# A change to a kernel

A Trainium2 kernel in raw Bass. Each change is traced through the code before it is run; then its result is given, and at the end why.

## The inputs

From the reference program:

~~~python
kernel_name = 'mk_decoder_postln_d1_seqx_r4_cb35d7'
~~~

The reference program's inputs, by name, type and shape:

~~~text
x: float32 [4, 1024, 256]
ctx_1024: float32 [4, 64, 256]
L0_attn_W_in: float32 [512, 256]
L0_attn_conv_w: float32 [256, 1, 5]
L0_attn_conv_b: float32 [256]
L0_attn_a_param: float32 [256]
L0_attn_W_out: float32 [256, 256]
L0_attn_ln_w: float32 [256]
L0_attn_ln_b: float32 [256]
L0_xattn_Wq: float32 [256, 256]
L0_xattn_Wk: float32 [256, 256]
L0_xattn_Wv: float32 [256, 256]
L0_xattn_gru_wih: float32 [768, 256]
L0_xattn_gru_whh: float32 [768, 256]
L0_xattn_gru_bih: float32 [768]
L0_xattn_gru_bhh: float32 [768]
L0_xattn_slot_norm_w: float32 [256]
L0_xattn_input_norm_w: float32 [256]
L0_ffn_gate_w: float32 [8, 256]
L0_ffn_expert_w: float32 [8, 256, 256]
~~~

## The kernel

This version passes the check below. Parts that the changes do not touch are left out, as marked.

~~~python
from contextlib import ExitStack
import concourse.bass as bass
from concourse import mybir
ALU = mybir.AluOpType
ACT = mybir.ActivationFunctionType
F32 = mybir.dt.float32
F32R = mybir.dt.float32r
I32 = mybir.dt.int32
AX_X = mybir.AxisListType.X
P = 128
BANK = 512
EPS_LN = 1e-5
# ... lines 13 to 18 left out
def decoder_layer(nc, x, xT, ctxT, vecs, w_inT, w_outT, wq, wkT, wvT, wihT, whhT, gateT, expertT,
# ... lines 20 to 55 left out
    with root:
# ... lines 57 to 125 left out
        score_mm, topped, exped, inverted = sem("score_mm"), sem("topped"), sem("exped"), sem("inverted")
        stack_hi, stack_lo, d_mm, d_ln, d_rd = sem("stack_hi"), sem("stack_lo"), sem("d_mm"), sem("d_ln"), sem("d_rd")
        attn_done, at_hi, at_lo = sem("attn_done"), sem("at_hi"), sem("at_lo")
# ... lines 129 to 167 left out
        sc = sb4("sc", [P, T])
# ... lines 169 to 189 left out
        PAIRS = ITERS * 2
        QU = 2 * U
        NB = 2 * J
        LAST = PAIRS - 1
# ... lines 194 to 337 left out
        with nc.Block() as block:
# ... lines 339 to 433 left out
            def _(act):
# ... lines 435 to 737 left out
                for k in range(1, LAST):
                    later = k + 2 < PAIRS
# ... lines 740 to 751 left out
                    if later:
                        squares(k, 0)
                    r_gate(k, 3)
                    if later:
# ... lines 756 to 762 left out
                    if later:
                        squares(k, 1)
                    r_gate(k, 5)
                    if later:
# ... lines 767 to 773 left out
                    if later:
                        squares(k, 2)
                    r_gate(k, 7)
                    if later:
                        ss_high(k + 2, 2)
                    n_gate(k, 7)
                    if not later:
                        act.wait_ge(d_mm, PAIRS)
                        act.wait_ge(at_lo, 2 * PAIRS)
# ... lines 783 to 852 left out
            def _(pool):
# ... lines 854 to 990 left out
                for k in range(1, LAST):
                    later = k + 2 < PAIRS
# ... lines 993 to 997 left out
                    for m in range(3):
                        difference(k, 2 * m + 2)
                        if later:
# ... lines 1001 to 1003 left out
                        if later:
# ... lines 1005 to 1023 left out
            def _(pe):
# ... lines 1025 to 1261 left out
                def unit(k, q, between=None):
# ... lines 1263 to 1281 left out
                    if q % U == 0:
                        pe.wait_ge(at_lo, 2 * k + h + 1)
# ... lines 1284 to 1427 left out
            def _(dve):
# ... lines 1429 to 1522 left out
                    dve.wait_ge(rstd_done, 1)
                    dve.wait_ge(score_mm, J)
                    dve.tensor_tensor_reduce(pair_banks(sc), psum[:, MB:MB + J, :], pair_banks(inv), scale=1.0,
                                             scalar=-3.0e38, op0=ALU.mult, op1=ALU.max,
                                             accum_out=small[:, 0:1]).then_inc(topped, 1)
                    dve.wait_ge(topped, 1)
                    dve.tensor_scalar(small[:, 1:2], small[:, 0:1], -1.0, None, ALU.mult).then_inc(topped, 1)
                def first_weights():
                    dve.wait_ge(exped, 1)
                    dve.reciprocal(small[:, 3:4], small[:, 2:3]).then_inc(inverted, 1)
                    dve.wait_ge(inverted, 1)
                    dve.tensor_scalar(stack_f[:], sc[:], small[:, 3:4], None, ALU.mult).then_inc(stack_lo, 1)
                def first_attention(h):
                    if h == 0:
                        dve.wait_ge(d_rd, 1)
                        dve.wait_ge(stack_lo, 1)
                        dve.tensor_tensor(sc[:], stack_f[:], inv[:], ALU.mult).then_inc(attn_done, 1)
                        dve.wait_ge(attn_done, 1)
                    mine, other = half(h), half(1 - h)
                    dve.tensor_copy(at[h][mine, :], sc[mine, :]).then_inc(at_hi, 1)
                    dve.wait_ge(at_hi, h + 1)
                    dve.tensor_tensor(at[h][other, :], sc[mine, :], at[h][mine, :].bitcast(F32),
                                      ALU.subtract).then_inc(at_lo, 1)
                for h in range(2):
                    mine, other = half(h), half(1 - h)
                    dve.memset(ones_h[mine, mine].bitcast(F32), 1.0).then_inc(consts_set, 1)
                    dve.memset(ones_h[mine, other].bitcast(F32), 0.0).then_inc(consts_set, 1)
                dve.wait_ge(vec_in, 16)
                add_biases()
                dve.wait_ge(consts_set, 14)
                hidden_parts()
                taps(0, 0)
                taps(0, 1)
                scan(0, 0)
                scan(0, 1)
                taps(1, 0)
                dve.wait_ge(consts_in, 80)
                residual(0)
                tap_step(1, 1, 0)
                offsets(0)
                for i in range(1, TAPS):
                    tap_step(1, 1, i)
                second(0)
                scan(1, 0)
                scan(1, 1)
                taps(2, 0)
                residual(1)
                tap_step(2, 1, 0)
                offsets(1)
                for i in range(1, TAPS):
                    tap_step(2, 1, i)
                second(1)
                scan(2, 0)
                scan(2, 1)
                taps(3, 0)
                offsets(2)
                residual(2)
                tap_step(3, 1, 0)
                offsets(3)
                for i in range(1, TAPS):
                    tap_step(3, 1, i)
                second(2)
                scan(3, 0)
                scan(3, 1)
                offsets(4)
                diagonal(0)
                diagonal(1)
                residual(3)
                offsets(5)
                second(3, 0, 1)
                first_tops()
                first_weights()
                second(3, 1, 2)
                first_attention(0)
                offsets(6)
                first_attention(1)
                def ss_low(f, m):
                    n = NB * (f - 2) + m
                    dve.wait_ge(ss_hi, n + 1)
                    dve.tensor_tensor(ssp[1][:, n % 2, :], square_sum(f, m), ssp[0][:, n % 2, :].bitcast(F32),
# ... lines 1603 to 1608 stand in the diff
                                             accum_out=small[:, 0:1]).then_inc(topped, 1)
                    dve.wait_ge(topped, 2 * f + 1)
                    dve.tensor_scalar(small[:, 1:2], small[:, 0:1], -1.0, None, ALU.mult).then_inc(topped, 1)
                def weights(f):
                    dve.wait_ge(exped, f + 1)
                    dve.reciprocal(small[:, 3:4], small[:, 2:3]).then_inc(inverted, 1)
                    dve.wait_ge(inverted, f + 1)
                    dve.tensor_scalar(stack[0][:], sc[:], small[:, 3:4], None, ALU.mult).then_inc(stack_hi, 1)
                    dve.wait_ge(stack_hi, f)
                    dve.scalar_tensor_tensor(out=stack[1][:], in0=sc[:], scalar=small[:, 3:4],
                                             in1=stack[0][:].bitcast(F32), op0=ALU.mult,
                                             op1=ALU.subtract).then_inc(stack_lo, 1)
                def attention(f):
                    dve.wait_ge(d_rd, f + 1)
                    dve.scalar_tensor_tensor(out=sc[:], in0=sc[:], scalar=small[:, 3:4], in1=inv[:],
                                             op0=ALU.mult, op1=ALU.mult).then_inc(attn_done, 1)
                    dve.wait_ge(attn_done, f + 1)
                def spread_attention(f, h):
                    n = 2 * f + h
                    a = at[n % 3]
                    mine, other = half(h), half(1 - h)
                    if n > 2:
                        dve.wait_ge(z_mm, U * (n - 2))
                    dve.tensor_copy(a[mine, :], sc[mine, :]).then_inc(at_hi, 1)
                    dve.wait_ge(at_hi, n + 1)
                    dve.tensor_tensor(a[other, :], sc[mine, :], a[mine, :].bitcast(F32),
                                      ALU.subtract).then_inc(at_lo, 1)
                def hidden_part(k, q):
                    c, u = q % C, QU * k + q
                    dve.wait_ge(r_act, u + 1)
                    dve.wait_ge(hn_mm, u + 1)
                    dve.scalar_tensor_tensor(out=X(u), in0=psum[:, HN_B, :], scalar=col(c, V_BHH + 2), in1=X(u),
                                             op0=ALU.add, op1=ALU.mult).then_inc(t_dve, 1)
                def input_part(k, q):
                    u = QU * k + q
                    dve.wait_ge(t_dve, u + 1)
                    dve.wait_ge(xn_mm, u + 1)
                    dve.tensor_tensor(X(u), psum[:, XN_B, :], X(u), ALU.add).then_inc(t2_dve, 1)
                def candidate(k, q):
                    hidden_part(k, q)
                    input_part(k, q)
                def mix(k, q):
                    h, j, c = place(q)
                    u = QU * k + q
                    if k == LAST and q > 2:
                        dve.wait_ge(n_act, u + 1)
                        dve.tensor_tensor(DF(u), full[:, c, seq(k, h), blk(j)], X(u), ALU.subtract).then_inc(d_dve, 1)
                        dve.wait_ge(d_dve, q - 2)
                    else:
                        dve.wait_ge(d_pool, u + 1)
                    dve.wait_ge(z_act, u + 1)
                    if q == 0 and k < 2:
                        dve.wait_ge(x1_saved[k], 16 * NB)
                    dve.tensor_tensor(Z(u), Z(u), DF(u), ALU.mult).then_inc(e_dve, 1)
                    dve.wait_ge(e_dve, u + 1)
                    dve.tensor_tensor(full[:, c, seq(k, h), blk(j)], X(u), Z(u), ALU.add).then_inc(s_dve, 1)
                def high(k, m):
                    h, j = m // J, m % J
                    dve.wait_ge(s_dve, QU * k + C * (m + 1))
                    dve.tensor_copy(slots[0][:, :, seq(k, h), blk(j)],
                                    full[:, :, seq(k, h), blk(j)]).then_inc(s_hi, 1)
                def settle(k, q):
                    mix(k, q)
                    if q % C == C - 1 and k + 2 < PAIRS:
                        high(k, q // C)
                def gate_centre():
                    dve.wait_ge(g_mean, 1)
                    gm = psum[:, S_B, 0:E].rearrange("p (a n) -> p a n", a=1).broadcast_to([P, C, E])
                    dve.tensor_tensor(eyeg[:, :, P:P + E], eyeg[:, :, P:P + E], gm, ALU.subtract).then_inc(g_set, 1)
                def score(n):
                    dve.wait_ge(tile_mm, n + 1)
                    halves = psum[:, BANK_OF[n], 0:C * CW].rearrange("p (c w) -> p w c", c=C)[:, P:CW, :]
                    dve.reduce_sum(scs[:, n, :], halves, AX_X).then_inc(score_ev, 1)
                def choose(g):
                    t0, n = GROUPS[g]
                    link = Chain(dve, route, 7 * g)
                    points, r, v = scs[:, t0:t0 + n, 0:E], rt[:, 0:n, :], mx[:, 0, 0:n]
                    h1, c1 = hot(g), cum(g)
                    def each(a):
                        return a.rearrange("p (t n) -> p t n", n=1).broadcast_to([P, n, E])
# ... lines 1689 to 1765 left out
                    link(dve.scalar_tensor_tensor(out=left, in0=left, scalar=0.0, in1=a_full[:], op0=ALU.max,
                                                  op1=ALU.min))
                    link(dve.tensor_tensor(cnt, counts(NGRP - 1), region[:, 0:E], ALU.subtract))
                    link(dve.tensor_scalar(whole, cnt, float(P - 1), None, ALU.add))
                    link(dve.tensor_scalar(whole, whole, -P, None, ALU.bitwise_and))
                    link(dve.tensor_copy(tiles_e, whole))
                    link(dve.tensor_tensor(left, tiles_e, left, ALU.subtract))
                    link(dve.tensor_tensor_scan(out=ends, data0=ones_f[:, 0:E], data1=left, initial=0.0,
                                                op0=ALU.mult, op1=ALU.add))
                    link(dve.tensor_tensor(firsts, ends, tiles_e, ALU.subtract))
                    link(dve.tensor_scalar(bounds[:, 0, E:E + 1], region[:, E:E + 1], 0.0, None, ALU.add))
                    link(dve.tensor_scalar(bounds[:, 1, E:E + 1], region[:, E:E + 1], -float(P), None, ALU.add))
                    link(dve.tensor_tensor(bounds[:, 0, 0:E], region[:, 0:E], firsts, ALU.subtract))
                    link(dve.scalar_tensor_tensor(out=bounds[:, 1, 0:E], in0=cnt, scalar=-float(P), in1=region[:, 0:E],
                                                  op0=ALU.add, op1=ALU.add))
                    link(dve.tensor_tensor(rises, bounds[:, :, 1:E + 1], bounds[:, :, 0:E], ALU.subtract))
                def last_places(link):
                    both = [P, 2, NLAST, E]
                    link(dve.tensor_tensor(passed, by_tile(i_tile[:, 0:NLAST], NLAST), by_expert(ends, NLAST), ALU.is_ge))
                    link(dve.tensor_tensor(
                        climbs, passed.rearrange("p (a i) e -> p a i e", a=1).broadcast_to(both),
                        rises.rearrange("p a (i e) -> p a i e", i=1).broadcast_to(both), ALU.mult))
                    link(dve.reduce_sum(t_two, climbs, AX_X))
                    link(dve.scalar_tensor_tensor(out=t_row, in0=t_two[:, 0], scalar=bounds[:, 0, 0:1],
                                                  in1=i_tile[:, 0:NLAST], op0=ALU.add, op1=ALU.add))
                    link(dve.scalar_tensor_tensor(out=t_min, in0=t_two[:, 1], scalar=bounds[:, 1, 0:1], in1=t_row,
                                                  op0=ALU.add, op1=ALU.min))
                    dve.tensor_scalar(t_base, t_min, 1.0, None, ALU.add).then_inc(base_set, 1)
                    link(dve.reduce_sum(t_exp, passed, AX_X))
                    dve.tensor_scalar(t_off, t_exp, float(E - 1), float(D), ALU.min, ALU.mult).then_inc(more_set, 1)
                    link(dve.tensor_tensor(t_cnt, t_row, t_min, ALU.subtract))
                    link(dve.tensor_scalar(t_dup, t_cnt, i_col[:], float(SKIP), ALU.is_gt, ALU.mult))
                def statistics(i):
                    dve.wait_ge(y_mm, i + 1)
                    dve.bn_stats(st3[:, i % TG, :], expert_out(i)).then_inc(bn_done, 1)
                    dve.wait_ge(bn_done, i + 1)
                    dve.bn_aggr(mv3[:, i // TG % 2, i % TG, :], st3[:, i % TG, :]).then_inc(agg, 1)
                def ring_part(g, at_col):
                    s0 = TG * (g % 4)
                    return gat[:, s0:s0 + TG, at_col]
                def variance(p):
                    r, t = part(p)
                    g = min(p, NG - 1)
                    dve.wait_ge(agg, TG * g + t.stop)
                    dve.tensor_tensor(mv3[:, r, t, 1], mv3[:, r, t, 1], ring_part(g, D)[:, t],
                                      ALU.add).then_inc(var_done, 1)
                def out_index(g):
                    if g >= 4:
                        dve.wait_ge(out_saved[g % 4], 16 * TG * (g // 4))
                    dve.wait_ge(turn_ev, TG * (g + 1))
                    if g < NE:
                        dve.tensor_copy(oidx[:, g % 4, :], ring_part(g, D + 1).bitcast(I32)).then_inc(idx_done, 1)
                    else:
                        dve.tensor_tensor(oidx[:, g % 4, :], ring_part(g, D + 1).bitcast(I32),
                                          t_dup[:, TG * (g - NE):TG * (g - NE + 1)], ALU.add).then_inc(idx_done, 1)
                def offset(p):
                    r, t = part(p)
                    dve.wait_ge(rs_done, p + 1)
                    if p > 1:
                        dve.wait_ge(out_ready, TG * (min(p, NG - 1) - 1))
                    dve.scalar_tensor_tensor(out=nm3[:, r, t], in0=mv3[:, r, t, 0], scalar=-1.0,
                                             in1=rs3[:, r, t], op0=ALU.mult, op1=ALU.mult).then_inc(nm_done, 1)
                candidate(0, 0)
                diagonal(2)
                diagonal(3)
                lows(2)
                candidate(0, 1)
                settle(0, 0)
                lows(B - 1, 0, H2 // 2)
                candidate(0, 2)
                settle(0, 1)
                lows(B - 1, H2 // 2, H2)
                candidate(0, 3)
                settle(0, 2)
                tops(1)
                candidate(0, 4)
                weights(1)
                settle(0, 3)
                ss_low(2, 0)
                candidate(0, 5)
# ... lines 1846 to 1857 stand in the diff
                    candidate(k, 0)
                    settle(k - 1, QU - 1)
                    candidate(k, 1)
# ... lines 1861 to 1866 stand in the diff
                    settle(k, 2)
                    if later:
                        ss_low(k + 2, 0)
                    candidate(k, 4)
                    weights(k + 1)
                    settle(k, 3)
                    candidate(k, 5)
                    settle(k, 4)
# ... lines 1875 to 1892 stand in the diff
                score(2)
                settle(LAST - 1, QU - 1)
                score(3)
                hidden_part(LAST, 0)
                score(4)
                input_part(LAST, 0)
                score(5)
                score(6)
                settle(LAST, 0)
                score(7)
                hidden_part(LAST, 1)
                score(8)
                input_part(LAST, 1)
                choose(0)
                score(9)
                score(10)
                settle(LAST, 1)
                add_block(4)
                destinations(0)
                side(0)
                score(11)
                hidden_part(LAST, 2)
                score(12)
                input_part(LAST, 2)
                score(13)
                score(14)
                settle(LAST, 2)
                score(15)
                hidden_part(LAST, 3)
                score(16)
                input_part(LAST, 3)
                choose(1)
                score(17)
                score(18)
                settle(LAST, 3)
                add_block(5)
                destinations(1)
                side(1)
                score(19)
                hidden_part(LAST, 4)
                input_part(LAST, 4)
                score(20)
                score(21)
                settle(LAST, 4)
                score(22)
                score(23)
                choose(2)
                hidden_part(LAST, 5)
                input_part(LAST, 5)
                destinations(2)
                side(2)
                settle(LAST, 5)
                add_block(6)
                hidden_part(LAST, 6)
                input_part(LAST, 6)
                score(24)
                soon_table()
                score(25)
                settle(LAST, 6)
                add_half(0)
                score(26)
                hidden_part(LAST, 7)
                score(27)
                input_part(LAST, 7)
                choose(3)
                settle(LAST, 7)
                add_half(1)
                destinations(3)
                side(3)
                for n in range(28, 32):
                    score(n)
                choose(4)
                statistics(0)
                statistics(1)
                side(4)
                destinations(4)
                statistics(2)
                variance(0)
                out_index(0)
                link = Chain(dve, tab, 14)
# ... lines 1973 to 2038 left out
~~~

## The check

Each version is built for the chip and then run in the instruction-level simulator with its race detector on. The run must end, and the outputs must be finite and agree with the reference within bounds. A version can fail by a data race, a semaphore race, a deadlock, NaN or inf, wrong values, a read of memory that it has not written, or a refusal by the build. The simulator fills memory that was never written with NaN and refuses most reads of bytes that still belong to an earlier tile.

## Change 1, to the kernel above

~~~diff
--- before.py
+++ after.py
@@ -1603,6 +1603,7 @@
                                       ALU.subtract).then_inc(ss_lo, 1)
                 def tops(f):
                     dve.wait_ge(rstd_done, f + 1)
+                    dve.wait_ge(at_lo, 2 * f)
                     dve.wait_ge(score_mm, J * f + J)
                     dve.tensor_tensor_reduce(pair_banks(sc), psum[:, S_B:S_B + J, :], pair_banks(inv), scale=1.0,
                                              scalar=-3.0e38, op0=ALU.mult, op1=ALU.max,
@@ -1846,12 +1847,11 @@
                 settle(0, 4)
                 ss_low(2, 1)
                 candidate(0, 6)
+                settle(0, 5)
                 attention(1)
                 spread_attention(1, 0)
-                settle(0, 5)
                 candidate(0, 7)
                 settle(0, 6)
-                spread_attention(1, 1)
                 ss_low(2, 2)
                 for k in range(1, LAST):
                     later = k + 2 < PAIRS
@@ -1861,6 +1861,7 @@
                     settle(k, 0)
                     ss_low(k + 1, 3)
                     candidate(k, 2)
+                    spread_attention(k, 1)
                     settle(k, 1)
                     tops(k + 1)
                     candidate(k, 3)
@@ -1875,18 +1876,16 @@
                     if later:
                         ss_low(k + 2, 1)
                     candidate(k, 6)
+                    settle(k, 5)
                     attention(k + 1)
-                    spread_attention(k + 1, 0)
-                    settle(k, 5)
                     if not later:
                         gate_centre()
+                    spread_attention(k + 1, 0)
                     candidate(k, 7)
-                    if later:
-                        settle(k, 6)
-                    spread_attention(k + 1, 1)
                     if not later:
+                        spread_attention(LAST, 1)
                         score(0)
-                        settle(k, 6)
+                    settle(k, 6)
                     if later:
                         ss_low(k + 2, 2)
                 score(1)
~~~

### Trace

1. The hunks in order.
- Hunk 1: `tops(f)` gains `dve.wait_ge(at_lo, 2 * f)` before the reduce that writes `sc`.
- Hunk 2: in the prologue `settle(0, 5)` moves ahead of `attention(1)`, and `spread_attention(1, 1)` is removed. Touches `sc`, `at[0]`, `at_hi`, `at_lo`, `z_mm`.
- Hunk 3: `spread_attention(k, 1)` is added in the loop after `candidate(k, 2)`, before `settle(k, 1)` and `tops(k + 1)`.
- Hunk 4: `settle(k, 5)` moves ahead of `attention(k + 1)`. `gate_centre()` now precedes `spread_attention(k + 1, 0)`. The h = 1 spread stays only for `LAST`. `settle(k, 6)` becomes unconditional, after `score(0)`.

2. Counts of `at_lo` and `at_hi`. Each spread adds 1 to each. New DVE order: `first_attention(0)`, `first_attention(1)` give 2; spread(1,0) gives 3. Trip k = 1: spread(1,1) gives 4, spread(2,0) gives 5. Middle trip k: spread(k,1) has n = 2k+1 and gives 2k+2; spread(k+1,0) gives 2k+3. Last trip k = LAST-1: spread(LAST-1,1), spread(LAST,0), spread(LAST,1), ending at 2·LAST+2 = 2·PAIRS. That matches `act.wait_ge(at_lo, 2 * PAIRS)`. The order of n is unchanged, so `dve.wait_ge(at_hi, n + 1)` is still met by its own copy.

3. Can the new wait be met? `tops(1)` needs `at_lo` ≥ 2, given by `first_attention(1)` earlier on the same queue. `tops(k + 1)` needs 2k+2, given by spread(k,1) just before `settle(k, 1)`. Every value has exactly one increment, issued earlier in the DVE stream. No hang and no ambiguity here.

4. Does `sc` still hold pair k's attention when spread(k,1) reads it? The printed writers of `sc` are `attention(f)` and `tops(f)`. `attention(k)` runs in trip k-1, and the next printed write is `tops(k + 1)`, after spread(k,1). The exp between `topped` and `exped` is on ACT; its lines are left out, and `topped` only rises inside `tops(k + 1)`. The overwrite by `tops(k + 1)` against the spread's reads is closed by `dve.wait_ge(at_lo, 2 * f)`: the subtract carries increment 2k+2 and itself waited on the copy through `at_hi`.

5. Deadlock through PE? `unit` has `pe.wait_ge(at_lo, 2 * k + h + 1)` at `q % U == 0`. The DVE runs candidates q = 0..7 and `settle(k - 1, QU - 1)`, so QU = 8 and U = 4. Unit (k,4), h = 1, needs 2k+2, now produced after `candidate(k, 2)`. Before that point the DVE waits on `hn_mm` and `xn_mm` ≥ 8k+3 (unit q = 2), and `settle(k, 0)` on `z_act` ≥ 8k+1. All belong to units before q = 4. The DVE also waits in `ss_low(k + 1, 3)` on `ss_hi`; the position of its producers on PE and ACT is in lines left out. The DVE itself reaches `ss_low(k + 1, 3)` before `candidate(k, 2)`, and nothing printed puts it behind unit (k,4).

6. The slot wait in the spread: `dve.wait_ge(z_mm, U * (n - 2))`. For spread(k,1), n = 2k+1 and the value is 4(2k-1) = 8k-4. For k = 1: `at[0]`, `z_mm` ≥ 4, the units of n = 0 that last used `at[0]`. For k = 2: `at[2]`, `z_mm` ≥ 12. These are units of pair k-1, long finished. Spread(k+1,0) needs 8k, and spread(LAST,1) needs 8·LAST-4, unit (LAST-1,3). Both are met before `candidate(k, 7)`. Slot n % 3 is written later than before, never earlier, so no reader of the old content is overtaken.

7. `attention(k + 1)` now follows `settle(k, 5)`. `mix(k, 5)` waits on `d_pool` and `z_act` ≥ 8k+6. These come from unit (k,5), which needs `at_lo` ≥ 2k+2, already given. Spread(k+1,0) is first needed by unit (k+1,0) and is issued before `candidate(k, 7)`. In the prologue, unit (0,5) needs 2. No cycle appears in the printed waits.

8. Neighbours of `attention`. It reads and writes `sc` in place after the reads in `weights(k + 1)`, guarded by `dve.wait_ge(d_rd, f + 1)`, unchanged. It ends on `dve.wait_ge(attn_done, f + 1)`, so both spreads read a finished `sc`, with `gate_centre()` in between or not. `gate_centre` touches `eyeg` and `psum[:, S_B]` under `g_mean`. Its producer is left out. It previously came after spread(LAST,0), and a cycle would need that producer on PE to sit behind unit (LAST,0). The DVE issued it before `candidate(LAST - 1, 7)` and before `settle(LAST - 1, 6)`, so its place is in pair LAST-1.

9. `settle(k, 6)` runs once per trip. For the last trip it still follows `score(0)`; for the others it follows `candidate(k, 7)`. Counts of `e_dve`, `s_dve` and `s_hi` keep their order, since the settles stay in sequence. No buffer, bank or operand is new.

10. No fault was found in the printed lines. The riskiest new access is the read of `sc` in `spread_attention(k, 1)` shortly before `tops(k + 1)` overwrites it, closed by `dve.wait_ge(at_lo, 2 * f)`. The remaining risk is a cycle through PE or ACT lines that are left out. The version is expected to pass.

Verdict before the run: it passes the check (chance of passing: 77 in 100).

### Result

The version passed the check. It also gave the right result on a Trainium2 chip.

## Why change 1 passed

A near version failed with a data race:

~~~text
RaceCondition: Single-core race (core 0)
WRITE(sc) without proper synchronization with prior op READ(sc) which is DVE instruction #316, but this WRITE is only synchronized with DVE instructions through #315.
Prior Instruction I-6560 : DVE TensorTensor wait:S[at_hi]>=4 out=[dt.float32r@at0_set:[[1024, 64], [1, 1024]]] in=[dt.float32@sc_set+65536:[[1024, 64], [1, 1024]], dt.float32@at0_set+65536:[[1024, 64], [1, 1024]]] op=AluOpType.subtract  update:S[at_lo]++1
[cut]
~~~

From that version to this one:

~~~diff
--- before.py
+++ after.py
@@ -1604,4 +1604,5 @@
                 def tops(f):
                     dve.wait_ge(rstd_done, f + 1)
+                    dve.wait_ge(at_lo, 2 * f)
                     dve.wait_ge(score_mm, J * f + J)
                     dve.tensor_tensor_reduce(pair_banks(sc), psum[:, S_B:S_B + J, :], pair_banks(inv), scale=1.0,
@@ -1861,6 +1862,6 @@
                     ss_low(k + 1, 3)
                     candidate(k, 2)
+                    spread_attention(k, 1)
                     settle(k, 1)
-                    spread_attention(k, 1)
                     tops(k + 1)
                     candidate(k, 3)
~~~

The weak place is `sc`: `spread_attention(k, 1)` now reads it shortly before the reduce in `tops(k + 1)` overwrites it. The message shows the rule at work: a VectorE write counts as ordered after an earlier VectorE read only through a wait or an explicit drain, not by queue order.

The message's reader waits `at_hi>=4`, writes `at0` and raises `at_lo`. That is the subtract of `spread_attention(1, 1)`, with n = 3 and 3 % 3 = 0. The write is not named and is likely the reduce of `tops(2)`. In the near version it followed the spread directly, and the last wait on a VectorE result, `dve.wait_ge(at_hi, n + 1)`, covered only the copy, likely #315.

Here `dve.wait_ge(at_lo, 2 * f)` asks for 4 in `tops(2)`, exactly that subtract's increment. `settle(k, 1)` now also stands between them, and its `dve.wait_ge(e_dve, u + 1)` waits on a later VectorE instruction, likely a second guard. Either change alone: not run. In the original kernel the spread ran a trip earlier, with such `t_dve` and `e_dve` waits before `tops`.

The Trainium skill, "VectorE: DVE Perf Modes", measures stale reads after a same-engine write; it does not say what a write after a read does on the chip. The near version on a chip: not run.

The trace in hindsight. Step 4 decided it: it named the overwrite of `sc` by `tops(k + 1)` and closed it with `dve.wait_ge(at_lo, 2 * f)` at 2k+2, which is 4 for the pair in the message. One phrase there is false: "The printed writers of `sc` are `attention(f)` and `tops(f)`"; `first_tops` and `first_attention(0)` write it too, both before the loop. The trace missed the `e_dve` wait in `settle(k, 1)` as a likely second guard. Steps 4 (the exp), 5 (`ss_hi` producers), 6 and 7 (units behind `z_mm`, `z_act`, `d_pool`) and 8 (`d_rd`, and a guess on `g_mean`) rested on left-out lines. The pass settles the doubt about a cycle through them.

To carry over. When a VectorE read of a reused buffer is moved close to the VectorE instruction that overwrites it, find before the write an explicit drain, or a wait whose count covers the increment of the last reader or of a later VectorE instruction, and recount the wait for the first trip. A wait on the instruction before that reader does not satisfy the race detector.
